# Image-patch tower with attention, quantised FFN, TTT layer and mixture of experts

A Trainium2 kernel in raw Bass, and a series of changes to it. Each change is traced through the code, then its result is given.

The kernel carries 16 images of 36 patches (576 rows) through patch embedding, attention, a feed-forward block with quantised weights, a test-time-training layer and a mixture of experts. Five engine programs stand in one block: sp moves data, pe multiplies and transposes, and act, dve and pool do the elementwise work; only hand-written semaphores order them against each other. `plan` hands out eight PSUM banks in rotation; `claim` makes pe wait until a bank's earlier uses are freed, and `wait_full` makes a reader wait for its fill. Many matmul operands are split into a high and a low half, and `PARTS` adds three of the four products. The attention loop pipelines eight image pairs, with three slots of P and two each of P16 and PT.

## The inputs

The reference program's inputs, by name, type and shape:

~~~text
x: float32 [16, 3, 96, 96]
L0_tok_W_proj: float32 [192, 768]
L0_tok_b_proj: float32 [192]
L0_attn_gamma: float32 [192]
L0_attn_beta: float32 [192]
L0_attn_w_qkv: float32 [192, 2304]
L0_attn_w_out: float32 [768, 192]
L0_attn_b_out: float32 [192]
L0_ffn_w_in: float32 [1024, 192]
L0_ffn_g_in: float32 [192]
L0_ffn_w_out: float32 [192, 512]
L0_ffn_g_out: float32 [512]
L1_attn_qkv_weight: float32 [576, 192]
L1_attn_q_bias: float32 [192]
L1_attn_v_bias: float32 [192]
L1_attn_proj_weight: float32 [192, 192]
L1_attn_proj_bias: float32 [192]
L1_attn_ttt_lr_weight: float32 [12, 1, 192]
L1_attn_ttt_lr_bias: float32 [12, 1]
L1_attn_ttt_norm_weight: float32 [12, 16]
L1_attn_ttt_norm_bias: float32 [12, 16]
L1_attn_W1: float32 [12, 16, 16]
L1_attn_b1: float32 [12, 1, 16]
L1_ffn_gate_w: float32 [8, 192]
L1_ffn_w13: float32 [8, 1024, 192]
L1_ffn_w2: float32 [8, 192, 512]
L1_ffn_norm_w: float32 [8, 192]
~~~

## The kernel

This version passes the check below. Parts that the changes do not touch are left out, as marked.

~~~python
import math
from contextlib import ExitStack
import numpy as np
import concourse.bass as bass
from concourse import mybir
F32, BF16, F16, U32 = mybir.dt.float32, mybir.dt.bfloat16, mybir.dt.float16, mybir.dt.uint32
ALU, ACT, AX = mybir.AluOpType, mybir.ActivationFunctionType, mybir.AxisListType
B, NP, D = 16, 36, 192
T = B * NP
CPP = 768
KC = CPP // 128
NT = -(-T // 128)
HF = D // 2
AH, AD = 12, 64
HP = AH // 2
PAIRS = B // 2
FH = 512
TH, TD = 12, 16
G3 = 3
TT = -(-B // G3)
TR = G3 * NP
E, CAP = 8, int(math.ceil(1.25 * 2 * T / 8))
SH = CAP // 2
PARTS = ((0, 0), (0, 1), (1, 0))
MAGIC = 12582912.0
ROWS = {}
# ... lines 27 to 31 left out
NROW = _at
def rows_of(i):
    return min(128, T - 128 * i)
def tower(nc, d, out, stage=99):
    ctx = ExitStack()
    with ctx:
        def sb(name, shape, dt=F32):
            return ctx.enter_context(nc.sbuf_tensor(name, shape, dt))
        def sem(name):
            return ctx.enter_context(nc.semaphore(name))
        bank = [ctx.enter_context(nc.psum_tensor(f"bank{i}", [128, 512], F32)) for i in range(8)]
        v_scr = nc.dram_tensor("v_scratch", (T, AH * 2 * AD), F16).ap()
        V_W, K_W, WQKV_W = B * HP * 128, HP * B * 72, 2 * 3 * AH * AD
# ... lines 45 to 84 left out
        P = carve(at, 3, 432)
        P16 = carve(at, 2, 2, 432, dt=F16)
        PT = carve(at, 2, 2, 768, rows=72, dt=F16)
# ... lines 88 to 96 left out
        QK = carve(at, TT, 2 * D, rows=TR)
        CZ = carve(at, TT, 2 * D + TH, rows=TR)
        XH = carve(at, TT, D, rows=TR)
        GG = carve(at, TT, D, rows=TR)
        SQ = carve(at, TT, D, rows=TR)
        Gm = carve(at, 2, G3, D, rows=TR)
        QTW = G3 * TR
# ... lines 104 to 114 left out
        zf = carve(at, 2, CAP, rows=HF)
        zp = carve(at, 2, 2, CAP, rows=HF, dt=F16)
        sgm = carve(at, 2, 2 * CAP)
        actf = carve(at, 4, CAP)
        actp = carve(at, 2, 4, CAP, dt=F16)
        yp = carve(at, 2, 2, D, rows=SH, dt=F16)
        yf = carve(at, 2, D, rows=SH)
        lg = carve(at, NT, E)
        top, topf = carve(at, NT, 8), carve(at, NT, 8)
        topi = carve(at, NT, 8).bitcast(U32)
        m1, m2, mk = carve(at, NT, E), carve(at, NT, E), carve(at, NT, E)
        mk16, pos16 = carve(at, NT, E, dt=F16), carve(at, NT, E, dt=F16)
        posf, cw, kp = carve(at, NT, E), carve(at, NT, E), carve(at, NT, E)
        cwp = carve(at, 2, NT, E, dt=F16)
        wts = carve(at, NT, 4)
        def q_tile(j, t, b):
            o = (j * TT + t) * QTW + TR * b
            return QTf[:, o:o + TR]
        def q_blocks(j, t):
            o = (j * TT + t) * QTW
            return QTf[:, o:o + G3 * (TR + NP)].rearrange("p (b n) -> p b n", b=G3)[:, :, 0:NP]
# ... lines 136 to 139 left out
        def row(name, r=128):
            o, n = ROWS[name]
            return rows[0:r, o:o + n]
        cols = sb("cols", [HF, 4])
        nw = sb("nw", [HF, 2, E])
        idf, idb, idh = sb("idf", [128, 128]), sb("idb", [128, 128], BF16), sb("idh", [128, 128], F16)
        tri, ones16 = sb("tri", [128, 128], F16), sb("ones16", [128, 128], F16)
        iota = sb("iota", [128, CAP], F16)
        iota8 = sb("iota8", [128, E])
        slot = sb("slot", [SH, 2])
# ... lines 150 to 152 left out
        stage13 = stage_a[0:HF, :].rearrange("p (j n) -> p j n", j=2)
        woraw = stage_a[:, 0:HP * D].rearrange("p (k n) -> p k n", k=HP)
        wiq, w2q = sb("wiq", [HF, 2, 2 * FH], BF16), sb("w2q", [128, 4, D], BF16)
        wa = sb("wa", [HF, 2, 2 * D])
# ... lines 157 to 175 left out
        kw = sb("kw", [128, NT])
        free = [sem(f"bank{i}_evacuated") for i in range(8)]
        full = [sem(f"bank{i}_filled") for i in range(8)]
        dve_s, act_s, pool_s, pe_s = sem("dve_step"), sem("act_step"), sem("pool_step"), sem("pe_step")
        ln_arg, ln_pow, ln_x = sem("ln_arg"), sem("ln_pow"), sem("ln_x")
        ld = {}
        def loaded(name):
            if name not in ld:
                ld[name] = sem(f"loaded_{name}")
            return ld[name]
        zeroed, idb_made = sem("zeroed"), sem("identity_bf16")
        v_stored, vbd_loaded = sem("v_stored"), sem("vbd_loaded")
        subbed, exped, rinved, normed, hbias = sem("subbed"), sem("exped"), sem("rinved"), sem("normed"), sem("hbias")
        q_ready, silu_done, y_done, sq_done, arg2, pow2, yi_done = (sem(n) for n in (
            "xi_quantised", "silu_done", "y_done", "ysq_done", "y_arg", "y_pow", "yi_quantised"))
        wq_part, wq_sum, wq_done = sem("weight_sums"), sem("weight_mean"), sem("weights_quantised")
        stage_free = sem("stage_free")
        bdw1_done, wz_sum = sem("bdw1_done"), sem("wz_sum")
        split_hi, split_lo = sem("split_hi"), sem("split_lo")
        x_hi, x_lo, wv_hi, wv_lo, wqk_hi, wqk_lo, wo_hi, wo_lo = (sem(n) for n in (
            "patch_hi", "patch_lo", "wv_hi", "wv_lo", "wqk_hi", "wqk_lo", "wo_hi", "wo_lo"))
        xn_f, xn_hi, xn_lo, q_hi, k_hi, v_hi, p_hi, p_lo, ao_hi = (sem(n) for n in (
            "xn_scaled", "xn_hi", "xn_lo", "q_hi", "k_hi", "v_hi", "p_hi", "p_lo", "ao_hi"))
        h_done = sem("h_done")
        tt_z, tt_sq, tt_var, tt_sqrt, tt_sig, tt_g, tt_gm = (sem(n) for n in (
            "ttt_z", "ttt_square", "ttt_var", "ttt_sqrt", "ttt_sigmoid", "ttt_grad", "ttt_masked"))
        tt_w1n, tt_qb, tt_zb, tt_out = sem("ttt_w1n"), sem("ttt_q_plus_beta"), sem("ttt_zb"), sem("ttt_out")
        mk_done, pos_done, lam, ex1, cw_done, xs_done = (sem(n) for n in (
            "mask_done", "pos_done", "logit_gap", "gap_exp", "cw_done", "xs_done"))
        oh_done, oht_done, z_f, z_done, sil, actf_done, act_done, yp_done = (sem(n) for n in (
            "onehot", "onehotT", "z_scaled", "z_split", "moe_silu", "act_f", "act_split", "y_split"))
        acth = sem("act_hi")
        fin, stored = sem("fin"), sem("stored")
        use, count = {}, [0] * 8
        ring = [0, list(range(8))]
        def plan(*key, at=None):
            if at is None:
                at = ring[1][ring[0] % len(ring[1])]
                ring[0] += 1
            use[key] = (at, count[at])
            count[at] += 1
# ... lines 217 to 221 left out
            for c in range(2):
                plan("v", i, c)
        for hp in range(HP):
            if hp == 1:
                plan("wmean")
            for n in range(2):
                plan("k", hp, n)
            for n in range(2):
                plan("q", hp, n)
        for s in range(PAIRS + 2):
            if s < PAIRS:
                plan("S", s)
            if 0 <= s - 1 < PAIRS:
                plan("PT", s - 1, 0)
                plan("PT", s - 1, 1)
            if 0 <= s - 2 < PAIRS:
                plan("PV", s - 2)
        for i in range(NT):
            plan("wo", i)
        for i in range(NT):
            plan("xiT", i)
        for i in range(NT):
            plan("gate", i)
            plan("up", i)
        for i in range(NT):
            plan("yiT", i)
# ... lines 248 to 285 left out
        def at_bank(*key):
            return bank[use[key][0]]
        def claim(eng, *key):
            b, n = use[key]
            if n:
                eng.wait_ge(free[b], n)
            return bank[b]
        def wait_full(eng, *key):
            b, n = use[key]
            eng.wait_ge(full[b], n + 1)
            return bank[b]
        def wait_evac(eng, *key):
            b, n = use[key]
            eng.wait_ge(free[b], n + 1)
        def fills(ins, *key):
            ins.then_inc(full[use[key][0]], 1)
        def frees(ins, *key):
            ins.then_inc(free[use[key][0]], 1)
        class Steps:
            def __init__(self, eng, s):
                self.eng, self.s, self.n = eng, s, 0
            def do(self, ins):
                ins.then_inc(self.s, 1)
                self.n += 1
            def settle(self):
                if self.n:
                    self.eng.wait_ge(self.s, self.n)
            def then(self, ins):
                self.do(ins)
                self.settle()
        def split_high(act, e):
            if e == 0:
                wait_full(act, "PV", PAIRS - 1)
            act.wait_ge(loaded("e13"), 16 * (e + 1))
            act.wait_ge(loaded("e2"), 16 * (e + 1))
            nc.scalar.activation(w13p[e][:, 0], stage13, ACT.Copy).then_inc(split_hi, 1)
            nc.scalar.activation(w2p[e][:, 0], stage2[:], ACT.Copy).then_inc(split_hi, 1)
        def split_low(pool, e):
            pool.wait_ge(split_hi, 2 * e + 2)
            nc.gpsimd.tensor_tensor(w13p[e][:, 1], stage13, w13p[e][:, 0], ALU.subtract).then_inc(split_lo, 1)
            nc.gpsimd.tensor_tensor(w2p[e][:, 1], stage2[:], w2p[e][:, 0], ALU.subtract).then_inc(split_lo, 1)
        block = ctx.enter_context(nc.Block())
        @block.sync
        def _(sp):
            def load(dst, name, src=None):
                sp.dma_start(dst, d[name] if src is None else src).then_inc(loaded(name), 16)
            for k in range(KC):
                sp.dma_start(xraw[:, k, :], d["xT"][:, k, :]).then_inc(loaded(f"x{k}"), 16)
                sp.dma_start(wpraw[:, k, :], d["wpT"][:, k, :]).then_inc(loaded(f"x{k}"), 16)
            load(rows[:], "rows", d["rows"].partition_broadcast(128))
            load(idf[:], "idf")
            load(cols[:], "cols")
            load(idh[:], "idh")
            for name, o in (("wv", 2 * AH * AD), ("wk", AH * AD), ("wq", 0)):
                load(wqkvraw[:, :, o:o + AH * AD], name, d["wqkv"][:, :, o:o + AH * AD])
            load(stage13, "w_in")
            load(stage2[:], "w_out2")
            for name, t in [("tri", tri), ("iota", iota), ("iota8", iota8), ("slot", slot),
                            ("bmask", bmask), ("bmaskT", bmaskT), ("bd", bd), ("nw", nw), ("wvT", wb[:, :, D:2 * D]),
                            ("wkn", wkn), ("w1s", w1s), ("wpj", wpj), ("gateT", gateT)]:
                load(t if name == "wvT" else t[:], name)
            load(wa[:], "wa")
            load(wb[:, :, 2 * D:], "lrT")
            sp.wait_ge(wq_done, 2)
            load(woraw, "woT")
            for i in range(NT):
                r = rows_of(i)
                wait_evac(sp, "v", i, 0)
                wait_evac(sp, "v", i, 1)
                sp.dma_start(v_scr[128 * i:128 * i + r, :], v_sb[0:r, i].rearrange("p h c x -> p (h c x)")).then_inc(v_stored, 16)
            sp.wait_ge(v_stored, 16 * NT)
            sp.wait_ge(zeroed, 2)
            src = v_scr.rearrange("(b k) (h y n) -> y k b h n", k=NP, h=HP, y=2)
            for b in range(B):
                for y_ in range(2):
                    sp.dma_start(Vbd[NP * y_:NP * y_ + NP, b, :, y_].rearrange("p h c x -> p h (c x)"),
                                 src[y_, :, b]).then_inc(vbd_loaded, 16)
            if stage >= 4:
                for e in range(E):
                    if e == 0:
                        sp.wait_ge(wo_lo, 1)
                    if e:
                        sp.wait_ge(split_lo, 2 * e)
                        sp.wait_ge(split_hi, 2 * e)
                    sp.dma_start(stage13, d["w13"][:, e]).then_inc(loaded("e13"), 16)
                    sp.dma_start(stage2[:], d["w2"][:, e]).then_inc(loaded("e2"), 16)
            for i in range(NT):
                r = rows_of(i)
                sp.wait_ge(fin, i + 1)
                sp.dma_start(out[128 * i:128 * i + r, :], h[0:r, i, :]).then_inc(stored, 16)
            sp.wait_ge(stored, 16 * NT)
            for name in ("rows", "idf", "cols", "wv", "wq", "wk", "w_in", "w_out2", "woT", "idh", "tri", "iota", "iota8", "slot", "bmask", "bmaskT", "bd", "nw", "wvT", "wkn", "w1s", "wpj", "gateT", "wa", "lrT"):
                sp.wait_ge(loaded(name), 16)
        @block.tensor
        def _(pe):
# ... lines 381 to 393 left out
            def x_transposed(key, ln):
                pe.wait_ge(loaded("idf"), 16)
                for i in range(NT):
                    r = rows_of(i)
                    bk = claim(pe, key, i)
                    pe.wait_ge(ln_x, NT * ln + i + 1)
                    for j in range(2):
                        ins = tr(bk[0:HF, 128 * j:128 * j + r], xc[0:r, i, HF * j:HF * j + HF], idf[0:r, 0:r])
                    fills(ins, key, i)
# ... lines 403 to 426 left out
                        for m, (a_, w_) in enumerate(PARTS):
                            for j in range(2):
                                ins = mm(bk[:, 0:288], wqkv[:, w_, j, o + 128 * hp:o + 128 * hp + 128],
                                         x16[:, a_, j, 288 * n:288 * n + 288], start=m + j == 0, stop=m == 2 and j == 1)
                        fills(ins, key, hp, n)
            for hp in range(HP):
                for n in range(2):
                    wait_evac(pe, "k", hp, n)
                    wait_evac(pe, "q", hp, n)
            for s in range(PAIRS + 2):
                if s < PAIRS:
                    bk = claim(pe, "S", s)
                    for x in range(2):
                        b = 2 * s + x
                        for hp in range(HP):
                            for n, (a_, w_) in enumerate(PARTS):
                                ins = mm(bk[64 * x:64 * x + 64, 72 * hp:72 * hp + 72], qT[:, a_, hp, NP * b:NP * b + 64],
                                         Kbd[:, w_, hp, b, :], start=n == 0, stop=n == 2)
                    fills(ins, "S", s)
                p = s - 1
                if 0 <= p < PAIRS:
                    for c, ready in enumerate((p_hi, p_lo)):
                        bk = claim(pe, "PT", p, c)
                        pe.wait_ge(ready, p + 1)
                        for hp in range(HP):
                            ins = tr(bk[0:72, :].bitcast(F16)[:, 128 * hp:128 * hp + 128], P16[:, p % 2, c, 72 * hp:72 * hp + 72], idh[:])
                        fills(ins, "PT", p, c)
                p = s - 2
                if 0 <= p < PAIRS:
                    wait_evac(pe, "PT", p, 0)
                    wait_evac(pe, "PT", p, 1)
                    if p == 0:
                        pe.wait_ge(vbd_loaded, 16 * 2 * B)
                    bk = claim(pe, "PV", p)
                    for hp in range(HP):
                        for x in range(2):
                            for n, (a_, w_) in enumerate(PARTS):
                                ins = mm(bk[:, 72 * hp + NP * x:72 * hp + NP * x + NP], Vbd[:, 2 * p + x, hp].rearrange("p y c x -> p (y c) x")[:, :, w_],
                                         PT[:, p % 2, a_, 128 * hp + 64 * x:128 * hp + 64 * x + NP], start=n == 0, stop=n == 2)
                    fills(ins, "PV", p)
            pe.wait_ge(wo_lo, 1)
            for i in range(NT):
                r = rows_of(i)
                wait_evac(pe, "PV", min(PAIRS - 1, (128 * (i + 1) - 1) // 72))
                bk = claim(pe, "wo", i)
                for hp in range(HP):
                    for n, (a_, w_) in enumerate(PARTS):
                        ins = mm(bk[0:r, 0:D], aoT[:, a_, hp, 128 * i:128 * i + r], woT[:, w_, hp, :],
                                 start=hp + n == 0, stop=hp == HP - 1 and n == 2)
                fills(ins, "wo", i)
# ... lines 477 to 479 left out
            for i in range(NT):
# ... lines 481 to 486 left out
                fills(ins, "xiT", i)
            pe.wait_ge(wq_done, 1)
            for i in range(NT):
                r = rows_of(i)
                wait_evac(pe, "xiT", i)
                for key, o in (("gate", FH), ("up", 0)):
# ... lines 493 to 495 left out
                    fills(ins, key, i)
            pe.wait_ge(wq_done, 2)
            for i in range(NT):
                r = rows_of(i)
# ... lines 500 to 646 left out
            def down(e):
                pe.wait_ge(act_done, e + 1)
                bk = claim(pe, "y", e)
                for s in range(2):
                    n = 0
                    for m in range(4):
                        for wx, ax in ((0, 0), (0, 1), (1, 0)):
                            ins = mm(bk[0:SH, D * s:D * s + D], actp[:, ax, m, SH * s:SH * s + SH], w2p[e][:, wx, m, :],
                                     start=n == 0, stop=n == 11)
                            n += 1
                fills(ins, "y", e)
# ... lines 658 to 681 left out
        def _(dve):
            st_ = Steps(dve, dve_s)
            v = nc.vector
            def stats(i, A, c, second=None):
                r = rows_of(i)
                st_.then(v.bn_stats(st[0:r, i, :], h[0:r, i, :]))
                st_.then(v.bn_aggr(mv[0:r, i, :], st[0:r, i, :]))
                if second:
                    st_.do(v.tensor_scalar(arg[0:r, NT + i:NT + i + 1], mv[0:r, i, 1:2], *second, ALU.mult, ALU.add))
                v.tensor_scalar(arg[0:r, i:i + 1], mv[0:r, i, 1:2], A, c, ALU.mult, ALU.add).then_inc(ln_arg, 1)
            def normalise(n, i, last=True):
                r = rows_of(i)
                dve.wait_ge(ln_pow, n)
                ins = v.tensor_scalar(xc[0:r, i, :], h[0:r, i, :], mv[0:r, i, 0:1], rs[0:r, i:i + 1], ALU.subtract, ALU.mult)
                if last:
                    ins.then_inc(ln_x, 1)
                return ins
# ... lines 699 to 731 left out
            def ternary_weights():
                bk = wait_full(dve, "wmean")
                st_.do(v.tensor_scalar(mw[:, 0:1], bk[:, 0:1], 1.0 / (2 * FH * D), 1e-5, ALU.mult, ALU.max))
                frees(v.tensor_scalar(mw[:, 1:2], bk[:, 1:2], 1.0 / (FH * D), 1e-5, ALU.mult, ALU.max), "wmean")
                wait_evac(dve, "wmean")
                st_.do(v.reciprocal(sw[:], mw[:]))
                st_.then(v.tensor_scalar(mwd[:], mw[:], 1.0 / 127.0, None, ALU.mult))
                for n, (w, q, r) in enumerate(((stage13, wiq, HF), (stage2, w2q, 128))):
                    st_.then(v.tensor_scalar(w[:], w[:], sw[0:r, n:n + 1], 1.0, ALU.mult, ALU.min))
                    st_.then(v.tensor_scalar(w[:], w[:], -1.0, MAGIC, ALU.max, ALU.add))
                    v.tensor_scalar(q[:], w[:], MAGIC, None, ALU.subtract).then_inc(wq_done, 1)
            for hp in range(HP):
                if hp == 2:
                    ternary_weights()
                for n in range(2):
                    bk = wait_full(dve, "k", hp, n)
                    if n == 0:
                        dve.wait_ge(zeroed, 1)
                    dve.wait_ge(k_hi, 2 * hp + n + 1)
                    for x in range(2):
                        o = slice(64 * x, 64 * x + 64)
                        ins = v.tensor_tensor(Kbd[o, 1, hp, 8 * n:8 * n + 8, NP * x:NP * x + NP],
                                              bk[o, 0:288].rearrange("p (b k) -> p b k", k=NP),
                                              Kbd[o, 0, hp, 8 * n:8 * n + 8, NP * x:NP * x + NP], ALU.subtract)
                    frees(ins, "k", hp, n)
                for n in range(2):
                    bk = wait_full(dve, "q", hp, n)
                    dve.wait_ge(q_hi, 2 * hp + n + 1)
                    o = slice(288 * n, 288 * n + 288)
                    frees(v.scalar_tensor_tensor(out=qT[:, 1, hp, o], in0=bk[:, 0:288], scalar=AD ** -0.5,
                                                 in1=qT[:, 0, hp, o], op0=ALU.mult, op1=ALU.subtract), "q", hp, n)
            for s in range(PAIRS + 2):
                if s < PAIRS:
                    bk = wait_full(dve, "S", s)
                    sv = bk[:, 0:432].rearrange("p (h k) -> p h k", k=NP)
                    st_.then(v.tensor_reduce(mx[:, s % 2, :], sv, AX.X, ALU.max))
                    if s >= 3:
                        dve.wait_ge(p_hi, s - 2)
                    frees(v.tensor_tensor(P[:, s % 3, :].rearrange("p (h k) -> p h k", k=NP), sv,
                                          mx[:, s % 2, :].unsqueeze(2).broadcast_to([128, AH, NP]), ALU.subtract), "S", s)
                p = s - 2
                if p >= 0:
                    bk = wait_full(dve, "PT", p, 1)
                    frees(v.tensor_copy(PT[:, p % 2, 1, :], bk[0:72, :].bitcast(F16)[:, 0:768]), "PT", p, 1)
                p = s - 1
                if 0 <= p < PAIRS:
                    dve.wait_ge(exped, p + 1)
                    st_.then(v.tensor_reduce(sm[:, p % 2, :], P[:, p % 3, :].rearrange("p (h k) -> p h k", k=NP), AX.X, ALU.add))
                    if p >= 2:
                        dve.wait_ge(normed, p - 1)
                    v.reciprocal(ri[:, p % 2, :], sm[:, p % 2, :]).then_inc(rinved, 1)
                    if p >= 2:
                        wait_full(dve, "PT", p - 2, 1)
                    dve.wait_ge(p_hi, p + 1)
                    v.tensor_tensor(P16[:, p % 2, 1, :], P[:, p % 3, :], P16[:, p % 2, 0, :], ALU.subtract).then_inc(p_lo, 1)
                p = s - 2
                if p >= 0:
                    bk = wait_full(dve, "PV", p)
                    dve.wait_ge(ao_hi, p + 1)
                    o = slice(72 * p, 72 * p + 72)
                    frees(v.tensor_tensor(aoT[:, 1, :, o], bk[:, 0:432].rearrange("p (h q) -> p h q", h=HP), aoT[:, 0, :, o],
                                          ALU.subtract), "PV", p)
            dve.wait_ge(hbias, 1)
            for i in range(NT):
                r = rows_of(i)
                bk = wait_full(dve, "wo", i)
# ... lines 798 to 891 left out
            def heads(ap, n):
                return ap[:, n * NH3:(n + 1) * NH3]
            def flat(x, n):
                return x[:, 3 * n:3 * n + 3, :].rearrange("p t (h c) -> p (t h) c", c=TD)
            def bc(ap):
                return ap.unsqueeze(2).broadcast_to([TR, NH3, TD])
            def rstd(n, k):
                a, b_, c_ = heads(hv[0], n), heads(hv[1], n), heads(hv[2], n)
                dve.wait_ge(tt_sq, k)
                st_.then(v.tensor_reduce(a, flat(SQ, n), AX.X, ALU.add))
                v.tensor_scalar(a, a, 1.0 / TD, 1e-6, ALU.mult, ALU.add).then_inc(tt_var, 1)
                dve.wait_ge(tt_sqrt, k)
                st_.then(v.reciprocal(b_, b_))
                st_.then(v.tensor_tensor(c_, b_, b_, ALU.mult))
                st_.then(v.tensor_tensor(c_, c_, a, ALU.mult))
                st_.then(v.tensor_scalar(c_, c_, -0.5, 1.5, ALU.mult, ALU.add))
                st_.then(v.tensor_tensor(b_, b_, c_, ALU.mult))
                return b_
# ... lines 910 to 1028 left out
            def onehots(e):
                if e >= 2:
                    wait_full(dve, "z", e - 2)
                for i in range(NT):
                    r = rows_of(i)
                    ins = v.tensor_scalar(oh[0:r, e % 2, i, :], iota[0:r, :], posf[0:r, i, e:e + 1], None, ALU.is_equal)
                    if i < NT - 1:
                        st_.do(ins)
                ins.then_inc(oh_done, 1)
            def onehots_t(e):
                wait_evac(dve, "posb", e, 0)
                wait_evac(dve, "posb", e, 1)
                if e >= 2:
                    dve.wait_ge(pe_s, e - 1)
                st_.do(v.tensor_scalar(ohT[:, e % 2, 0, :], posb[:, :], slot[:, 0:1], None, ALU.is_equal))
                v.tensor_scalar(ohT[:, e % 2, 1, :], posb[:, :], slot[:, 1:2], None, ALU.is_equal).then_inc(oht_done, 1)
            def z_split(e):
                wait_evac(dve, "z", e)
                if e >= 1:
                    wait_full(dve, "u", e - 1, 1)
                st_.then(v.tensor_copy(zp[:, 0], zf[:, :, :]))
                v.tensor_tensor(zp[:, 1], zf[:, :, :], zp[:, 0], ALU.subtract).then_inc(z_done, 1)
# ... lines 1051 to 1092 left out
        def _(act):
            st_ = Steps(act, act_s)
            a = nc.scalar.activation
            for k in range(KC):
                act.wait_ge(loaded(f"x{k}"), 32)
                a(xpT[:, 0, k, :], xraw[:, k, :], ACT.Copy).then_inc(x_hi, 1)
                a(wp16[:, 0, k, :], wpraw[:, k, :], ACT.Copy).then_inc(x_hi, 1)
            act.wait_ge(loaded("cols"), 16)
            act.wait_ge(loaded("wv"), 16)
            a(wqkv[:, 0, :, 1536:], wqkvraw[:, :, 1536:], ACT.Copy).then_inc(wv_hi, 1)
            for i in range(NT):
                r = rows_of(i)
# ... lines 1105 to 1109 left out
                wait_evac(act, "xnT", i)
                a(x16[:, 0, :, 128 * i:128 * i + r], xnT[:, :, 128 * i:128 * i + r], ACT.Copy).then_inc(xn_hi, 1)
            for n, name in enumerate(("wk", "wq")):
                act.wait_ge(loaded(name), 16)
                o = slice(768 - 768 * n, 1536 - 768 * n)
                a(wqkv[:, 0, :, o], wqkvraw[:, :, o], ACT.Copy).then_inc(wqk_hi, 1)
            for i in range(NT):
                r = rows_of(i)
                for c in range(2):
                    bk = wait_full(act, "v", i, c)
                    a(v_sb[0:r, i, 6 * c:6 * c + 6, :, 0], bk[0:r, 0:384].rearrange("p (h c) -> p h c", h=6),
                      ACT.Copy).then_inc(v_hi, 1)
            act.wait_ge(zeroed, 1)
            for hp in range(HP):
                for n in range(2):
                    bk = wait_full(act, "k", hp, n)
                    for x in range(2):
                        o = slice(64 * x, 64 * x + 64)
                        ins = a(Kbd[o, 0, hp, 8 * n:8 * n + 8, NP * x:NP * x + NP],
                                bk[o, 0:288].rearrange("p (b k) -> p b k", k=NP), ACT.Copy)
                    ins.then_inc(k_hi, 1)
                for n in range(2):
                    bk = wait_full(act, "q", hp, n)
                    a(qT[:, 0, hp, 288 * n:288 * n + 288], bk[:, 0:288], ACT.Copy, scale=AD ** -0.5).then_inc(q_hi, 1)
            act.wait_ge(loaded("woT"), 16)
            a(woT[:, 0], woraw, ACT.Copy).then_inc(wo_hi, 1)
            for s in range(PAIRS + 2):
                if s < PAIRS:
                    wait_evac(act, "S", s)
                    a(P[:, s % 3, :], P[:, s % 3, :], ACT.Exp).then_inc(exped, 1)
                p = s - 2
                if 0 <= p < PAIRS:
                    if p >= 2:
                        wait_full(act, "PV", p - 2)
                    bk = wait_full(act, "PT", p, 0)
                    frees(a(PT[:, p % 2, 0, :], bk[0:72, :].bitcast(F16)[:, 0:768], ACT.Copy), "PT", p, 0)
                p = s - 1
                if 0 <= p < PAIRS:
                    act.wait_ge(normed, p + 1)
                    if p >= 2:
                        wait_full(act, "PT", p - 2, 0)
                    a(P16[:, p % 2, 0, :], P[:, p % 3, :], ACT.Copy).then_inc(p_hi, 1)
                p = s - 2
                if 0 <= p < PAIRS:
                    bk = wait_full(act, "PV", p)
                    a(aoT[:, 0, :, 72 * p:72 * p + 72], bk[:, 0:432].rearrange("p (h q) -> p h q", h=HP),
                      ACT.Copy).then_inc(ao_hi, 1)
            if stage < 2:
                return
            moe = stage >= 4
            if moe:
                split_high(act, 0)
            for i in range(NT):
                r = rows_of(i)
                bk = wait_full(act, "xiT", i)
                frees(a(xiT[:, :, 128 * i:128 * i + r], bk[0:HF, :].bitcast(BF16)[:, 0:256].rearrange("p (j n) -> p j n", j=2)[:, :, 0:r],
                        ACT.Copy), "xiT", i)
            def yit(i):
                r = rows_of(i)
                bk = wait_full(act, "yiT", i)
                if i >= 2:
                    wait_full(act, "down", i - 2)
                frees(a(yiT[:, i % 2, :, 0:r], bk[:, :].bitcast(BF16)[:, 0:512].rearrange("p (m n) -> p m n", m=4)[:, :, 0:r],
                        ACT.Copy), "yiT", i)
            for i in range(NT):
                r = rows_of(i)
# ... lines 1176 to 1191 left out
            for i in range(NT):
                r = rows_of(i)
                bk = wait_full(act, "x1T", i)
                frees(a(xnT[:, :, 128 * i:128 * i + r], bk[0:HF, 0:256].rearrange("p (j n) -> p j n", j=2)[:, :, 0:r],
                        ACT.Copy), "x1T", i)
            for n in range(2):
                for t in range(3 * n, 3 * n + 3):
# ... lines 1199 to 1202 left out
            def roots(k):
                n = k % 2
                act.wait_ge(tt_var, k + 1)
                a(hv[1][:, n * 36:n * 36 + 36], hv[0][:, n * 36:n * 36 + 36], ACT.Sqrt).then_inc(tt_sqrt, 1)
# ... lines 1207 to 1211 left out
            for t in range(TT):
                bk = wait_full(act, "QT", t)
                for j in range(2):
                    ins = a(q_blocks(j, t), bk[0:HF, TR * j:TR * j + TR].rearrange("p (b k) -> p b k", k=NP), ACT.Copy)
                frees(ins, "QT", t)
            act.wait_ge(loaded("bmask"), 16)
            def zb(u):
                bk = wait_full(act, "Z", u)
                wait_full(act, "gb", u)
                act.wait_ge(tt_gm, u + 1)
                frees(a(GG[:, u, :], bk[0:TR, 0:D], ACT.Copy), "Z", u)
            for t in range(TT + 1):
                if t < TT:
# ... lines 1225 to 1227 left out
                    for b in range(G3):
                        ins = a(Gm[:, t % 2, b, :], GG[:, t, :], ACT.Copy, scale=bmask[:, b:b + 1])
                        if b < G3 - 1:
                            st_.do(ins)
# ... lines 1232 to 1248 left out
            for i in range(NT):
# ... lines 1250 to 1253 left out
                frees(a(xnT[:, :, 128 * i:128 * i + r], bk[0:HF, 0:256].rearrange("p (j n) -> p j n", j=2)[:, :, 0:r],
                        ACT.Copy), "x2T", i)
            split_high(act, 6)
            act.wait_ge(lam, 1)
            a(wts[:, :, 1], wts[:, :, 0], ACT.Exp).then_inc(ex1, 1)
            for s in range(E):
                if s >= 1:
                    act.wait_ge(oht_done, s)
                for c in range(2):
                    bk = wait_full(act, "posb", s, c)
                    n = (384, T - 384)[c]
                    frees(a(posb[:, 384 * c:384 * c + n], bk[0:SH, 0:n], ACT.Copy), "posb", s, c)
                bk = wait_full(act, "z", s)
                if s >= 1:
# ... lines 1268 to 1270 left out
                for j in range(2):
                    st_.do(a(zf[:, j, :], bk[0:HF, CAP * j:CAP * j + CAP], ACT.Copy, scale=nw[:, j, s:s + 1]))
                frees(a(cws[:, s % 2, :], bk[0:SH, 2 * CAP:2 * CAP + 2], ACT.Copy), "z", s)
                for rnd in range(2):
                    bk = wait_full(act, "g", s, rnd)
# ... lines 1276 to 1280 left out
                if s >= 1:
                    wait_full(act, "y", s - 1)
                a(actp[:, 0], actf[:, :, :], ACT.Copy).then_inc(acth, 1)
                if s == 0:
                    split_high(act, 7)
        @block.gpsimd
        def _(pool):
            st_ = Steps(pool, pool_s)
            g = nc.gpsimd
            g.memset(half_[:], -0.5).then_inc(pool_s, 1)
# ... lines 1291 to 1297 left out
            def power(sem_in, n, i, o, sem_out):
                r = rows_of(i)
                pool.wait_ge(sem_in, n)
                g.tensor_tensor(rs[0:r, o + i:o + i + 1], arg[0:r, o + i:o + i + 1], half_[0:r, 0:1], ALU.pow).then_inc(sem_out, 1)
            for i in range(NT):
                power(ln_arg, i + 1, i, 0, ln_pow)
            for n in range(2):
                pool.wait_ge(wqk_hi, n + 1)
                o = slice(768 - 768 * n, 1536 - 768 * n)
                g.tensor_tensor(wqkv[:, 1, :, o], wqkvraw[:, :, o], wqkv[:, 0, :, o], ALU.subtract).then_inc(wqk_lo, 1)
            pool.wait_ge(wqk_lo, 2)
            pool.wait_ge(wv_lo, 1)
            wait_full(pool, "embed", NT - 1)
            g.memset(arenaV[0:72, :], 0.0).then_inc(zeroed, 1)
            pool.wait_ge(ln_x, NT)
            pool.wait_ge(loaded("rows"), 16)
            for i in range(NT):
                r = rows_of(i)
                ins = g.tensor_tensor(h[0:r, i, :], h[0:r, i, :], row("b_out", r), ALU.add)
                if i < NT - 1:
                    st_.do(ins)
            ins.then_inc(hbias, 1)
            pool.wait_ge(wo_hi, 1)
            g.tensor_tensor(woT[:, 1], woraw, woT[:, 0], ALU.subtract).then_inc(wo_lo, 1)
            for p in range(PAIRS):
                pool.wait_ge(rinved, p + 1)
                pv = P[:, p % 3, :].rearrange("p (h k) -> p h k", k=NP)
                g.tensor_tensor(pv, pv, ri[:, p % 2, :].unsqueeze(2).broadcast_to([128, AH, NP]), ALU.mult).then_inc(normed, 1)
            if stage < 2:
                return
            for i in range(NT):
                power(ln_arg, NT + i + 1, i, 0, ln_pow)
            if stage >= 4:
                split_low(pool, 0)
            for i in range(NT):
                power(arg2, i + 1, i, NT, pow2)
                if stage >= 4 and i == 2:
                    split_low(pool, 1)
            if stage < 3:
                return
            for i in range(NT):
                power(ln_arg, 2 * NT + i + 1, i, 0, ln_pow)
            if stage >= 4:
                split_low(pool, 2)
            wait_full(pool, "down", NT - 1)
            g.memset(QTf, 0.0).then_inc(zeroed, 1)
            pool.wait_ge(ln_x, 2 * NT)
            for i in range(NT):
                r = rows_of(i)
# ... lines 1347 to 1350 left out
            if stage >= 4:
                split_low(pool, 3)
            pool.wait_ge(tt_g, 2)
            for t in range(TT):
                wait_evac(pool, "A", t)
                ins = g.tensor_tensor(CZ[:, t, 0:D], QK[:, t, 0:D], row("tb", TR), ALU.add)
                if t < TT - 1:
                    st_.do(ins)
            ins.then_inc(tt_qb, 1)
            if stage < 4:
                return
            split_low(pool, 4)
            split_low(pool, 5)
            wait_full(pool, "proj", NT - 1)
            st_.then(g.memset(lg[:], 0.0))
            g.memset(posf[:], 0.0).then_inc(zeroed, 1)
            for i in range(NT):
                power(ln_arg, 3 * NT + i + 1, i, 0, ln_pow)
                power(ln_arg, 3 * NT + i + 1, i, NT, pow2)
            split_low(pool, 6)
            split_low(pool, 7)
def laid_out(x):
    c = np.ascontiguousarray
    def tiles(a, p):
        return c(a.reshape(a.shape[0] // p, p, *a.shape[1:]).swapaxes(0, 1))
# ... lines 1376 to 1382 left out
    return {
# ... lines 1384 to 1387 left out
        "wqkv": tiles(x["L0_attn_w_qkv"], HF),
        "woT": tiles(x["L0_attn_w_out"], 128),
        "w_in": tiles(x["L0_ffn_w_in"].T, HF),
        "w_out2": tiles(x["L0_ffn_w_out"].T, 128),
# ... lines 1392 to 1402 left out
        "idh": np.eye(128, dtype=np.float16),
        "tri": np.triu(np.ones((128, 128)), 1).astype(np.float16),
        "iota": c(np.broadcast_to(np.arange(CAP), (128, CAP)).astype(np.float16)),
        "iota8": c(np.broadcast_to(np.arange(E), (128, E)).astype(np.float32)),
        "slot": np.arange(CAP).reshape(2, SH).T.astype(np.float32).copy(),
        "bmask": (img[:, None] == np.arange(G3)).astype(np.float32),
        "bmaskT": c((img[:, None] == np.arange(G3)).astype(np.float32).T),
        "bd": (head[:, None] == head[None, :]).astype(np.float32),
    }
STAGE = 99
def kernel(**inputs):
    import concourse.bacc as _bacc
    from concourse.bass_utils import run_bass_kernel_spmd as _run
    nc = _bacc.Bacc("TRN2", target_bir_lowering=False, num_devices=1)
    arrays = laid_out({k: np.asarray(v) for k, v in inputs.items()})
    d = {}
    for name, a in arrays.items():
        d[name] = nc.dram_tensor(f"in_{name}", a.shape, mybir.dt.from_np(a.dtype), kind="ExternalInput").ap()
    out = nc.dram_tensor("out_0", (T, D), F32, kind="ExternalOutput").ap()
    tower(nc, d, out, STAGE)
    r = _run(nc, [{f"in_{k}": a for k, a in arrays.items()}], core_ids=[0])
    return r.results[0]["out_0"].reshape(B, NP, D)
~~~

## The check

Each version is built for the chip and then run in the instruction-level simulator with its race detector on. The run must end, and the outputs must be finite and agree with the reference within bounds. A version can fail by a data race (a PSUM bank conflict among them), a semaphore race, a deadlock, NaN or inf, wrong values, a read of memory that it has not written, or a refusal by the build. The simulator fills memory that was never written with NaN and refuses most reads of bytes that still belong to an earlier tile.

## Change 1, to the kernel above

~~~diff
--- before.py
+++ after.py
@@ -433,7 +433,7 @@
                 for n in range(2):
                     wait_evac(pe, "k", hp, n)
                     wait_evac(pe, "q", hp, n)
-            for s in range(PAIRS + 2):
+            for s in range(PAIRS + 3):
                 if s < PAIRS:
                     bk = claim(pe, "S", s)
                     for x in range(2):
@@ -443,7 +443,7 @@
                                 ins = mm(bk[64 * x:64 * x + 64, 72 * hp:72 * hp + 72], qT[:, a_, hp, NP * b:NP * b + 64],
                                          Kbd[:, w_, hp, b, :], start=n == 0, stop=n == 2)
                     fills(ins, "S", s)
-                p = s - 1
+                p = s - 2
                 if 0 <= p < PAIRS:
                     for c, ready in enumerate((p_hi, p_lo)):
                         bk = claim(pe, "PT", p, c)
@@ -451,7 +451,7 @@
                         for hp in range(HP):
                             ins = tr(bk[0:72, :].bitcast(F16)[:, 128 * hp:128 * hp + 128], P16[:, p % 2, c, 72 * hp:72 * hp + 72], idh[:])
                         fills(ins, "PT", p, c)
-                p = s - 2
+                p = s - 3
                 if 0 <= p < PAIRS:
                     wait_evac(pe, "PT", p, 0)
                     wait_evac(pe, "PT", p, 1)
@@ -760,19 +760,21 @@
                     o = slice(288 * n, 288 * n + 288)
                     frees(v.scalar_tensor_tensor(out=qT[:, 1, hp, o], in0=bk[:, 0:288], scalar=AD ** -0.5,
                                                  in1=qT[:, 0, hp, o], op0=ALU.mult, op1=ALU.subtract), "q", hp, n)
-            for s in range(PAIRS + 2):
+            for s in range(PAIRS + 3):
+                p = s - 2
+                if 0 <= p < PAIRS:
+                    if p >= 2:
+                        wait_full(dve, "PT", p - 2, 1)
+                    dve.wait_ge(p_hi, p + 1)
+                    v.tensor_tensor(P16[:, p % 2, 1, :], P[:, p % 3, :], P16[:, p % 2, 0, :], ALU.subtract).then_inc(p_lo, 1)
                 if s < PAIRS:
                     bk = wait_full(dve, "S", s)
                     sv = bk[:, 0:432].rearrange("p (h k) -> p h k", k=NP)
                     st_.then(v.tensor_reduce(mx[:, s % 2, :], sv, AX.X, ALU.max))
                     if s >= 3:
-                        dve.wait_ge(p_hi, s - 2)
+                        dve.wait_ge(p_lo, s - 2)
                     frees(v.tensor_tensor(P[:, s % 3, :].rearrange("p (h k) -> p h k", k=NP), sv,
                                           mx[:, s % 2, :].unsqueeze(2).broadcast_to([128, AH, NP]), ALU.subtract), "S", s)
-                p = s - 2
-                if p >= 0:
-                    bk = wait_full(dve, "PT", p, 1)
-                    frees(v.tensor_copy(PT[:, p % 2, 1, :], bk[0:72, :].bitcast(F16)[:, 0:768]), "PT", p, 1)
                 p = s - 1
                 if 0 <= p < PAIRS:
                     dve.wait_ge(exped, p + 1)
@@ -780,12 +782,14 @@
                     if p >= 2:
                         dve.wait_ge(normed, p - 1)
                     v.reciprocal(ri[:, p % 2, :], sm[:, p % 2, :]).then_inc(rinved, 1)
+                p = s - 2
+                if 0 <= p < PAIRS:
+                    bk = wait_full(dve, "PT", p, 1)
                     if p >= 2:
-                        wait_full(dve, "PT", p - 2, 1)
-                    dve.wait_ge(p_hi, p + 1)
-                    v.tensor_tensor(P16[:, p % 2, 1, :], P[:, p % 3, :], P16[:, p % 2, 0, :], ALU.subtract).then_inc(p_lo, 1)
-                p = s - 2
-                if p >= 0:
+                        wait_full(dve, "PV", p - 2)
+                    frees(v.tensor_copy(PT[:, p % 2, 1, :], bk[0:72, :].bitcast(F16)[:, 0:768]), "PT", p, 1)
+                p = s - 3
+                if 0 <= p < PAIRS:
                     bk = wait_full(dve, "PV", p)
                     dve.wait_ge(ao_hi, p + 1)
                     o = slice(72 * p, 72 * p + 72)
@@ -1133,7 +1137,7 @@
                     a(qT[:, 0, hp, 288 * n:288 * n + 288], bk[:, 0:288], ACT.Copy, scale=AD ** -0.5).then_inc(q_hi, 1)
             act.wait_ge(loaded("woT"), 16)
             a(woT[:, 0], woraw, ACT.Copy).then_inc(wo_hi, 1)
-            for s in range(PAIRS + 2):
+            for s in range(PAIRS + 3):
                 if s < PAIRS:
                     wait_evac(act, "S", s)
                     a(P[:, s % 3, :], P[:, s % 3, :], ACT.Exp).then_inc(exped, 1)
@@ -1149,7 +1153,7 @@
                     if p >= 2:
                         wait_full(act, "PT", p - 2, 0)
                     a(P16[:, p % 2, 0, :], P[:, p % 3, :], ACT.Copy).then_inc(p_hi, 1)
-                p = s - 2
+                p = s - 3
                 if 0 <= p < PAIRS:
                     bk = wait_full(act, "PV", p)
                     a(aoT[:, 0, :, 72 * p:72 * p + 72], bk[:, 0:432].rearrange("p (h q) -> p h q", h=HP),
~~~

The change delays the PT and PV steps of the attention loop by one iteration on pe, moves p_lo to the top of the dve iteration, and lengthens the loops to PAIRS + 3. Two things are to be checked: whether pe's new claim order agrees, bank by bank, with the unchanged plan order, and whether every reader of P[:, s % 3] has finished before dve's subtraction rewrites it.

plan still lists S(s), PT(s-1, 0), PT(s-1, 1), PV(s-2) over eight rotating banks. Counted from S(0), the banks receive S(0), S(3), S(5), S(7); S(1), PT(2, 0), PT(4, 0), PT(6, 0); PT(0, 1), PV(1), PV(3), PV(5); S(2), S(4), S(6), PT(7, 0); and four lists of PT and PV with rising pairs. pe now claims S(s), PT(s-2, c), PV(s-3) and meets every list in its own order, so no `claim` awaits a later fill of pe. The p_lo that PT(s-2, 1) needs is dve's first work at step s, ahead of its wait for S(s).

P has three slots, so step s rewrites pair s-3. Its readers are act's Exp, dve's sum, pool's multiply, act's P16 copy and dve's subtraction into P16. That subtraction follows p_hi, which follows normed, rinved and exped in turn. `dve.wait_ge(p_lo, s - 2)` awaits exactly pair s-3's increment and so covers all five. The low halves of P16 and PT that dve reuses are guarded by `wait_full` on PT(p-2, 1) and PV(p-2), and act rewrites the high half of P16 that dve's subtraction reads after a normed whose rinved dve raises later than that subtraction. Eleven steps bring s-3 to 7.

Verdict: it passes the check.

Result: the version passed the check.

## Change 2, on top of change 1

~~~diff
--- before.py
+++ after.py
@@ -184,7 +184,7 @@
                 ld[name] = sem(f"loaded_{name}")
             return ld[name]
         zeroed, idb_made = sem("zeroed"), sem("identity_bf16")
-        v_stored, vbd_loaded = sem("v_stored"), sem("vbd_loaded")
+        v_stored, vbd_loaded = sem("v_stored"), [sem(f"v_of_pair{p}_loaded") for p in range(PAIRS)]
         subbed, exped, rinved, normed, hbias = sem("subbed"), sem("exped"), sem("rinved"), sem("normed"), sem("hbias")
         q_ready, silu_done, y_done, sq_done, arg2, pow2, yi_done = (sem(n) for n in (
             "xi_quantised", "silu_done", "y_done", "ysq_done", "y_arg", "y_pow", "yi_quantised"))
@@ -228,14 +228,14 @@
                 plan("k", hp, n)
             for n in range(2):
                 plan("q", hp, n)
-        for s in range(PAIRS + 2):
+        for s in range(PAIRS + 3):
             if s < PAIRS:
                 plan("S", s)
-            if 0 <= s - 1 < PAIRS:
-                plan("PT", s - 1, 0)
-                plan("PT", s - 1, 1)
             if 0 <= s - 2 < PAIRS:
-                plan("PV", s - 2)
+                plan("PT", s - 2, 0)
+                plan("PT", s - 2, 1)
+            if 0 <= s - 3 < PAIRS:
+                plan("PV", s - 3)
         for i in range(NT):
             plan("wo", i)
         for i in range(NT):
@@ -346,8 +346,6 @@
                 load(t if name == "wvT" else t[:], name)
             load(wa[:], "wa")
             load(wb[:, :, 2 * D:], "lrT")
-            sp.wait_ge(wq_done, 2)
-            load(woraw, "woT")
             for i in range(NT):
                 r = rows_of(i)
                 wait_evac(sp, "v", i, 0)
@@ -359,7 +357,9 @@
             for b in range(B):
                 for y_ in range(2):
                     sp.dma_start(Vbd[NP * y_:NP * y_ + NP, b, :, y_].rearrange("p h c x -> p h (c x)"),
-                                 src[y_, :, b]).then_inc(vbd_loaded, 16)
+                                 src[y_, :, b]).then_inc(vbd_loaded[b // 2], 16)
+            sp.wait_ge(wq_done, 2)
+            load(woraw, "woT")
             if stage >= 4:
                 for e in range(E):
                     if e == 0:
@@ -443,7 +443,7 @@
                                 ins = mm(bk[64 * x:64 * x + 64, 72 * hp:72 * hp + 72], qT[:, a_, hp, NP * b:NP * b + 64],
                                          Kbd[:, w_, hp, b, :], start=n == 0, stop=n == 2)
                     fills(ins, "S", s)
-                p = s - 2
+                p = s - 1
                 if 0 <= p < PAIRS:
                     for c, ready in enumerate((p_hi, p_lo)):
                         bk = claim(pe, "PT", p, c)
@@ -451,12 +451,11 @@
                         for hp in range(HP):
                             ins = tr(bk[0:72, :].bitcast(F16)[:, 128 * hp:128 * hp + 128], P16[:, p % 2, c, 72 * hp:72 * hp + 72], idh[:])
                         fills(ins, "PT", p, c)
-                p = s - 3
+                p = s - 2
                 if 0 <= p < PAIRS:
                     wait_evac(pe, "PT", p, 0)
                     wait_evac(pe, "PT", p, 1)
-                    if p == 0:
-                        pe.wait_ge(vbd_loaded, 16 * 2 * B)
+                    pe.wait_ge(vbd_loaded[p], 16 * 4)
                     bk = claim(pe, "PV", p)
                     for hp in range(HP):
                         for x in range(2):
@@ -1135,8 +1134,6 @@
                 for n in range(2):
                     bk = wait_full(act, "q", hp, n)
                     a(qT[:, 0, hp, 288 * n:288 * n + 288], bk[:, 0:288], ACT.Copy, scale=AD ** -0.5).then_inc(q_hi, 1)
-            act.wait_ge(loaded("woT"), 16)
-            a(woT[:, 0], woraw, ACT.Copy).then_inc(wo_hi, 1)
             for s in range(PAIRS + 3):
                 if s < PAIRS:
                     wait_evac(act, "S", s)
@@ -1158,6 +1155,9 @@
                     bk = wait_full(act, "PV", p)
                     a(aoT[:, 0, :, 72 * p:72 * p + 72], bk[:, 0:432].rearrange("p (h q) -> p h q", h=HP),
                       ACT.Copy).then_inc(ao_hi, 1)
+                if s == 4:
+                    act.wait_ge(loaded("woT"), 16)
+                    a(woT[:, 0], woraw, ACT.Copy).then_inc(wo_hi, 1)
             if stage < 2:
                 return
             moe = stage >= 4
@@ -1321,12 +1321,13 @@
                 if i < NT - 1:
                     st_.do(ins)
             ins.then_inc(hbias, 1)
-            pool.wait_ge(wo_hi, 1)
-            g.tensor_tensor(woT[:, 1], woraw, woT[:, 0], ALU.subtract).then_inc(wo_lo, 1)
             for p in range(PAIRS):
                 pool.wait_ge(rinved, p + 1)
                 pv = P[:, p % 3, :].rearrange("p (h k) -> p h k", k=NP)
                 g.tensor_tensor(pv, pv, ri[:, p % 2, :].unsqueeze(2).broadcast_to([128, AH, NP]), ALU.mult).then_inc(normed, 1)
+                if p == 4:
+                    pool.wait_ge(wo_hi, 1)
+                    g.tensor_tensor(woT[:, 1], woraw, woT[:, 0], ALU.subtract).then_inc(wo_lo, 1)
             if stage < 2:
                 return
             for i in range(NT):
~~~

The change returns pe's PT and PV to s - 1 and s - 2, shifts the plan order, splits vbd_loaded by pair, and moves the woT load and split later. Two things are to be checked: whether pe's claims, made in an order other than plan's, leave no circular wait with dve's p_lo, and whether the woT and wo_hi waits inside the act and pool loops can always be met.

plan now runs S(s), PT(s-2, c), PV(s-3), while pe claims S(s), PT(s-1, c), PV(s-2). Four banks hold S(0), PV(0), PV(2), PV(4); S(1), S(4), S(6), PT(6, 0); S(2), PT(2, 0), PT(4, 0), PT(6, 1); S(3), S(5), S(7), PT(7, 1). The others begin with PT(0, 0), PT(0, 1), PT(1, 0), PT(1, 1) and end with PV(5), PT(7, 0), PV(6), PV(7). pe reaches each list in order. PT(s-1, 1) awaits a p_lo that dve issues at the top of step s+1, before dve awaits S(s+1). Each bank that pe claims at step s has its last use freed by dve or act before their step s; besides its bank, PV(s-2) needs step s copies of PT and 4 × 16 from its pair's loads, so no circle closes.

act reaches s == 4 needing normed 4, raised by pool at p = 3. The woT load waits on wq_done, raised before dve's attention loop; sp's other waits ahead of it already preceded the Vbd loads in the version it starts from. pool awaits wo_hi only after its p = 4 multiply has raised normed 5, which act needs at s == 5. wo_lo then releases pe's wo and the e13 load.

Verdict: it passes the check.

Result: the version passed the check.

## Change 3, on top of change 1

~~~diff
--- before.py
+++ after.py
@@ -228,14 +228,14 @@
                 plan("k", hp, n)
             for n in range(2):
                 plan("q", hp, n)
-        for s in range(PAIRS + 2):
+        for s in range(PAIRS + 3):
             if s < PAIRS:
                 plan("S", s)
-            if 0 <= s - 1 < PAIRS:
-                plan("PT", s - 1, 0)
-                plan("PT", s - 1, 1)
             if 0 <= s - 2 < PAIRS:
-                plan("PV", s - 2)
+                plan("PT", s - 2, 0)
+                plan("PT", s - 2, 1)
+            if 0 <= s - 3 < PAIRS:
+                plan("PV", s - 3)
         for i in range(NT):
             plan("wo", i)
         for i in range(NT):
@@ -1137,7 +1137,7 @@
                     a(qT[:, 0, hp, 288 * n:288 * n + 288], bk[:, 0:288], ACT.Copy, scale=AD ** -0.5).then_inc(q_hi, 1)
             act.wait_ge(loaded("woT"), 16)
             a(woT[:, 0], woraw, ACT.Copy).then_inc(wo_hi, 1)
-            for s in range(PAIRS + 3):
+            for s in range(PAIRS + 2):
                 if s < PAIRS:
                     wait_evac(act, "S", s)
                     a(P[:, s % 3, :], P[:, s % 3, :], ACT.Exp).then_inc(exped, 1)
~~~

The change reorders plan so that PT and PV come at s - 2 and s - 3 over PAIRS + 3 steps, and sets act's attention loop to PAIRS + 2 steps. Two things are to be checked: whether plan's order for each bank agrees with the order in which pe claims it, and whether act's loop still raises ao_hi for every PV that dve waits on.

plan now goes over 11 steps and lists S(s), PT(s-2, 0), PT(s-2, 1), PV(s-3). pe, from the version it starts from, claims S(s), PT(s-2, 0), PT(s-2, 1), PV(s-3) over the same 11 steps. The two sequences are identical, so every bank's use numbers rise in pe's claim order, and this place holds.

act's loop now has s from 0 to 9. Its PV copy uses p = s - 3, so p ends at 6 and ao_hi receives seven increments. dve still runs to s = 10, where p = 7 makes `dve.wait_ge(ao_hi, p + 1)` ask for 8. act has left the loop and goes on to `wait_full(act, "xiT", i)`. pe's wo for i = 3 awaits the freeing of PV(511 // 72), which is PV(7), and dve frees it only after that ao_hi wait. xiT comes after wo on pe, so act waits for pe, pe for dve, and dve for an increment that act no longer issues. pool waits for ln_arg at 6 from dve, and sp waits for the split_lo that pool would raise next. The version deadlocks.

Verdict: it deadlocks.

Result: the version deadlocked.

~~~text
DeadlockException: Deadlock detected!
simulate(): machine quiescent with 27 timeline(s) still parked — deadlock:
  core 0 I-1419: parked on SemWait { wait: SyncWait { sync_type: semaphore, id: 104, ant_name: Some("bank4_evacuated"), wait_mode: sem_ge_imm, wait_value: Some(10), wait_reg: None }, receive_overhead_ns: 12 }
  core 0 I-143: parked on SemWait { wait: SyncWait { sync_type: semaphore, id: 146, ant_name: Some("split_lo"), wait_mode: sem_ge_imm, wait_value: Some(2), wait_reg: None }, receive_overhead_ns: 0 }
  core 0 I-3488: parked on SemWait { wait: SyncWait { sync_type: semaphore, id: 163, ant_name: Some("ao_hi"), wait_mode: sem_ge_imm, wait_value: Some(8), wait_reg: None }, receive_overhead_ns: 7 }
[cut]
~~~
